# A change to a kernel

A Trainium2 kernel in Tile for eight cores. Each change is traced through the code before it is run; then its result is given, and at the end why.

## The reference

~~~python
import numpy as np
import jax
import jax.numpy as jnp
def _softmax(x, axis=-1):
    return jax.nn.softmax(x, axis=axis)
def _gelu(x):
    return jax.nn.gelu(x, approximate=True)
def _silu(x):
    return jax.nn.silu(x)
def _sigmoid(x):
    return jax.nn.sigmoid(x)
def _layernorm(x, axis=-1, eps=1e-05):
    m = jnp.mean(x, axis=axis, keepdims=True)
    v = jnp.var(x, axis=axis, keepdims=True)
    return (x - m) / jnp.sqrt(v + eps)
def _scatter_add(tgt, idx, src, axis=0):
    return tgt.at[idx].add(src)
def _segment_sum(src, seg, n):
    return jax.ops.segment_sum(src, seg, n)
kernel_name = 'mk_seq_postln_d1_jaxref_r8_19f16a'
def setup_float32(seed: int=0):
    np.random.seed(seed)
    _w = jnp.asarray
    def _L0_attn_setup():
        import jax, jax.numpy as jnp
        import numpy as np
        EMBED_DIM = 128
        key = jax.random.key(0)
        ks = jax.random.split(key, 9)
        B, S, D = (4, 512, EMBED_DIM)
        s = 1.0 / np.sqrt(D)
        inp = {'x': jax.random.normal(ks[0], (B, S, D), dtype=jnp.float32)}
        names = ['q', 'k', 'v', 'out']
        for i, n in enumerate(names):
            inp[f'w_{n}'] = jax.random.uniform(ks[1 + 2 * i], (D, D), jnp.float32, -s, s)
            inp[f'b_{n}'] = jax.random.uniform(ks[2 + 2 * i], (D,), jnp.float32, -s, s)
        return inp
    _L0_attn_in = _L0_attn_setup()
    def _L0_ffn_setup():
        import jax, jax.numpy as jnp
        import numpy as np
        IN_DIM = 128
        HIDDEN = 128
        OUT_DIM = 128
        NUM_EXPERTS = 16
        TOP_K = 2
        ROUTER_TEMP = 1.0
        LN_EPS = 1e-05
        def _layernorm(h, g, b):
            mu = jnp.mean(h, axis=-1, keepdims=True)
            var = jnp.mean(jnp.square(h - mu), axis=-1, keepdims=True)
            return (h - mu) * jax.lax.rsqrt(var + LN_EPS) * g + b
        key = jax.random.key(0)
        ks = jax.random.split(key, 8)
        s_in = 1.0 / np.sqrt(IN_DIM)
        s_h = 1.0 / np.sqrt(HIDDEN)
        x = jax.random.normal(ks[0], (4, 256, IN_DIM), dtype=jnp.float32)
        Wr = jax.random.uniform(ks[1], (IN_DIM, NUM_EXPERTS), jnp.float32, -s_in, s_in)
        br = jax.random.uniform(ks[2], (NUM_EXPERTS,), jnp.float32, -s_in, s_in)
        W1 = jax.random.uniform(ks[3], (NUM_EXPERTS, IN_DIM, HIDDEN), jnp.float32, -s_in, s_in)
        b1 = jax.random.uniform(ks[4], (NUM_EXPERTS, HIDDEN), jnp.float32, -s_in, s_in)
        g1 = jnp.ones((NUM_EXPERTS, HIDDEN), jnp.float32)
        be1 = jnp.zeros((NUM_EXPERTS, HIDDEN), jnp.float32)
        W2 = jax.random.uniform(ks[5], (NUM_EXPERTS, HIDDEN, OUT_DIM), jnp.float32, -s_h, s_h)
        b2 = jax.random.uniform(ks[6], (NUM_EXPERTS, OUT_DIM), jnp.float32, -s_h, s_h)
        return {'x': x, 'Wr': Wr, 'br': br, 'W1': W1, 'b1': b1, 'g1': g1, 'be1': be1, 'W2': W2, 'b2': b2}
    _L0_ffn_in = _L0_ffn_setup()
    _d = {'L0_attn_x': _L0_attn_in['x'], 'L0_attn_w_q': _L0_attn_in['w_q'], 'L0_attn_b_q': _L0_attn_in['b_q'], 'L0_attn_w_k': _L0_attn_in['w_k'], 'L0_attn_b_k': _L0_attn_in['b_k'], 'L0_attn_w_v': _L0_attn_in['w_v'], 'L0_attn_b_v': _L0_attn_in['b_v'], 'L0_attn_w_out': _L0_attn_in['w_out'], 'L0_attn_b_out': _L0_attn_in['b_out'], 'L0_ffn_Wr': _L0_ffn_in['Wr'], 'L0_ffn_br': _L0_ffn_in['br'], 'L0_ffn_W1': _L0_ffn_in['W1'], 'L0_ffn_b1': _L0_ffn_in['b1'], 'L0_ffn_g1': _L0_ffn_in['g1'], 'L0_ffn_be1': _L0_ffn_in['be1'], 'L0_ffn_W2': _L0_ffn_in['W2'], 'L0_ffn_b2': _L0_ffn_in['b2']}
    _x0 = _d['L0_attn_x']
    _d['L0_attn_x'] = jax.random.normal(jax.random.fold_in(jax.random.key(0), 1), (8, 1024, 128), dtype=_x0.dtype)
    del _x0
    return _d
def reference_float32(L0_attn_x, L0_attn_w_q, L0_attn_b_q, L0_attn_w_k, L0_attn_b_k, L0_attn_w_v, L0_attn_b_v, L0_attn_w_out, L0_attn_b_out, L0_ffn_Wr, L0_ffn_br, L0_ffn_W1, L0_ffn_b1, L0_ffn_g1, L0_ffn_be1, L0_ffn_W2, L0_ffn_b2):
    def _L0_attn_ref(x, w_q, b_q, w_k, b_k, w_v, b_v, w_out, b_out):
        import jax, jax.numpy as jnp
        import numpy as np
        EMBED_DIM = 128
        D = x.shape[-1]
        scaling = 1.0 / jnp.sqrt(jnp.asarray(D, x.dtype))
        q = jnp.einsum('bsd,ed->bse', x, w_q) + b_q
        k = jnp.einsum('bsd,ed->bse', x, w_k) + b_k
        v = jnp.einsum('bsd,ed->bse', x, w_v) + b_v
        scores = jnp.einsum('bqd,bkd->bqk', q, k) * scaling
        attn = jax.nn.softmax(scores, axis=-1)
        out = jnp.einsum('bqk,bkd->bqd', attn, v)
        return jnp.einsum('bsd,ed->bse', out, w_out) + b_out
    def _L0_ffn_ref(x, Wr, br, W1, b1, g1, be1, W2, b2):
        import jax, jax.numpy as jnp
        import numpy as np
        IN_DIM = 128
        HIDDEN = 128
        OUT_DIM = 128
        NUM_EXPERTS = 16
        TOP_K = 2
        ROUTER_TEMP = 1.0
        LN_EPS = 1e-05
        def _layernorm(h, g, b):
            mu = jnp.mean(h, axis=-1, keepdims=True)
            var = jnp.mean(jnp.square(h - mu), axis=-1, keepdims=True)
            return (h - mu) * jax.lax.rsqrt(var + LN_EPS) * g + b
        orig_shape = x.shape[:-1]
        x_flat = x.reshape(-1, x.shape[-1])
        logits = (x_flat @ Wr + br) / max(ROUTER_TEMP, 1e-06)
        probs = jax.nn.softmax(logits, axis=-1)
        topk_w, topk_idx = jax.lax.top_k(probs, TOP_K)
        topk_w = topk_w / jnp.clip(jnp.sum(topk_w, axis=-1, keepdims=True), 1e-09)
        h = jnp.einsum('nc,ech->neh', x_flat, W1) + b1
        h = _layernorm(h, g1, be1)
        h = jax.nn.gelu(h, approximate=False)
        expert_out = jnp.einsum('neh,eho->neo', h, W2) + b2
        sel = jnp.take_along_axis(expert_out, topk_idx[:, :, None], axis=1)
        y_flat = jnp.sum(sel * topk_w[:, :, None], axis=1)
        return y_flat.reshape(*orig_shape, y_flat.shape[-1])
    x = L0_attn_x
    x = _layernorm(x + _L0_attn_ref(x, L0_attn_w_q, L0_attn_b_q, L0_attn_w_k, L0_attn_b_k, L0_attn_w_v, L0_attn_b_v, L0_attn_w_out, L0_attn_b_out), axis=-1)
    x = _layernorm(x + _L0_ffn_ref(x, L0_ffn_Wr, L0_ffn_br, L0_ffn_W1, L0_ffn_b1, L0_ffn_g1, L0_ffn_be1, L0_ffn_W2, L0_ffn_b2), axis=-1)
    return x
_drawn_inputs = setup_float32
def setup_float32(seed=0):
    import zlib
    import numpy as np
    out = dict(_drawn_inputs(seed))
    spreads = {'L0_ffn_g1': (1.0, 0.2), 'L0_ffn_be1': (0.0, 0.292)}
    factors = {'L0_attn_b_q': 21.397, 'L0_attn_b_k': 64.0}
    for name, (base, spread) in spreads.items():
        noise = np.random.default_rng([zlib.crc32(name.encode()), seed]).standard_normal(out[name].shape)
        drawn = base * np.exp(spread * noise) if base else spread * noise
        out[name] = jnp.asarray(drawn.astype(out[name].dtype))
    for name, factor in factors.items():
        out[name] = (out[name] * factor).astype(out[name].dtype)
    return out
def setup_inputs():
    return {k: jnp.asarray(v).astype(jnp.bfloat16) for k, v in setup_float32(0).items()}
def reference(**inputs):
    out = reference_float32(**{k: v.astype(jnp.float32) for k, v in inputs.items()})
    return jax.tree.map(lambda v: v.astype(jnp.bfloat16), out)
~~~

## The kernel

This version passes the check below.

~~~python
import concourse.tile as tile
import concourse.bass as bass
from concourse import mybir
dt = mybir.dt
AF = mybir.ActivationFunctionType
ALU = mybir.AluOpType
AX = mybir.AxisListType
BF = dt.bfloat16
F32 = dt.float32
I32 = dt.int32
ISQ = 1.0 / (128.0 ** 0.5)
BETA = 0.25
def input_shard_spec():
    return {"L0_attn_x": (("core_a", "core_b", "hbm"), None, None)}
def kernel(tc, ins, outs):
    nc = tc.nc
    V, S, G, T = nc.vector, nc.scalar, nc.gpsimd, nc.tensor
    out = outs[0]
    PS = bass.MemoryType.PSUM
    with (
        tc.tile_pool(name="c", bufs=1) as c,
        tc.tile_pool(name="w", bufs=6) as wk,
        tc.tile_pool(name="ck", bufs=6) as ck,
        tc.tile_pool(name="s", bufs=6) as sm,
        tc.tile_pool(name="pq", bufs=5, space=PS) as pq,
        tc.tile_pool(name="ph", bufs=3, space=PS) as ph,
    ):
        ET = mybir.EngineType
        with tc.manual_schedule(engines={ET.PE, ET.Activation, ET.DVE, ET.Pool}):
            zero = c.tile([128, 512], BF, name="zero")
            V.memset(zero[:], 0.0)
            fb = ph.tile([128, 512], F32, name="h")
            for _ in range(8):
                T.matmul(fb[:], zero[:, 0:128], zero[:], start=True, stop=True)
            xb = c.tile([128, 8, 128], BF, name="xb")
            nc.sync.dma_start(out=xb[:], in_=ins["L0_attn_x"][0].rearrange("(p t) c -> p t c", t=8))
            wl = {}
            for n, e in (("k", S), ("q", S), ("v", nc.sync), ("out", S)):
                wl[n] = c.tile([128, 128], BF, name="w" + n)
                e.dma_start(out=wl[n][:], in_=ins["L0_attn_w_" + n][:, :])
            bq = c.tile([128, 1], BF, name="bq")
            nc.sync.dma_start(out=bq[:], in_=ins["L0_attn_b_q"][:].unsqueeze(1))
            wr = c.tile([128, 16], BF, name="wr")
            nc.sync.dma_start(out=wr[:], in_=ins["L0_ffn_Wr"][:, :])
            w1 = c.tile([128, 16, 128], BF, name="w1")
            nc.sync.dma_start(out=w1[:], in_=ins["L0_ffn_W1"][:].rearrange("e c h -> c e h"))
            bv = c.tile([128, 1], BF, name="bv")
            nc.sync.dma_start(out=bv[:], in_=ins["L0_attn_b_v"][:].unsqueeze(1))
            boc = c.tile([128, 1], BF, name="boc")
            nc.sync.dma_start(out=boc[:], in_=ins["L0_attn_b_out"][:].unsqueeze(1))
            w2 = c.tile([128, 16, 128], BF, name="w2")
            nc.sync.dma_start(out=w2[:], in_=ins["L0_ffn_W2"][:].rearrange("e h o -> h e o"))
            b1 = c.tile([16, 128], BF, name="b1")
            nc.sync.dma_start(out=b1[:], in_=ins["L0_ffn_b1"][:, :])
            be = c.tile([128, 128], BF, name="be")
            G.memset(be[:], 0.0)
            nc.sync.dma_start(out=be[0:16], in_=ins["L0_ffn_be1"][:, :])
            b2 = c.tile([128, 128], BF, name="b2")
            G.memset(b2[:], 0.0)
            nc.sync.dma_start(out=b2[0:16], in_=ins["L0_ffn_b2"][:, :])
            brb = c.tile([128, 16], BF, name="brb")
            nc.sync.dma_start(out=brb[:], in_=ins["L0_ffn_br"][:].partition_broadcast(128))
            gb = c.tile([128, 8, 128], BF, name="gb")
            gv = ins["L0_ffn_g1"][:].rearrange("(j two) h -> two j h", two=2)
            nc.sync.dma_start(out=gb[0:64], in_=gv[0].partition_broadcast(64))
            nc.sync.dma_start(out=gb[64:128], in_=gv[1].partition_broadcast(64))
            ir = c.tile([128, 128], dt.int16, name="ir")
            G.iota(ir[:], pattern=[[1, 128]], base=0, channel_multiplier=0)
            ipi = c.tile([128, 1], dt.int16, name="ipi")
            G.iota(ipi[:], pattern=[[0, 1]], base=0, channel_multiplier=1)
            ip = c.tile([128, 1], F32, name="ip")
            V.tensor_copy(ip[:], ipi[:])
            idn = c.tile([128, 128], BF, name="idn")
            V.tensor_scalar(idn[:], ir[:], ip[:], None, ALU.is_equal)
            Gc = c.tile([128, 144], BF, name="Gc")
            V.tensor_scalar(Gc[:, 0:128], idn[:], -1.0 / 128, None, ALU.add)
            cen = Gc[:, 0:128]
            tri = c.tile([128, 128], BF, name="tri")
            V.tensor_scalar(tri[:], ir[:], ip[:], None, ALU.is_ge)
            iA = c.tile([128, 40, 16], BF, name="iA")
            irb = ir[:, 0:40].unsqueeze(2).to_broadcast([128, 40, 16])
            V.tensor_scalar(iA[:], irb, 1.0, None, ALU.add)
            iB = c.tile([128, 40, 16], BF, name="iB")
            V.tensor_scalar(iB[:], irb, -1.0, 40.0, ALU.mult, ALU.add)
            b1s = c.tile([1, 128], BF, name="b1s")
            V.memset(b1s[:], 1.0 / (128 * BETA))
            nbeta = c.tile([128, 1], F32, name="nbeta")
            V.memset(nbeta[:], -BETA)
            Mall = c.tile([128, 8, 16], BF, name="Mall")
            one = c.tile([128, 128], BF, name="one")
            G.memset(one[:], 1.0)
            n40 = c.tile([128, 1], F32, name="n40")
            n24 = c.tile([128, 128], BF, name="n24")
            G.memset(n24[:], -24.0 / 128)
            xs2 = c.tile([128, 9], F32, name="xs2")
            uz = c.tile([128, 9], BF, name="uz")
            z4 = c.tile([128, 1], F32, name="z4")
            safe = c.tile([128, 1], F32, name="safe")
            fl = c.tile([128, 1], F32, name="fl")
            fi = c.tile([128, 1], I32, name="fi")
            evf = c.tile([128, 8, 1], F32, name="evf")
            WTs = []
            for h in range(2):
                WTs.append(c.tile([128, 4, 128], BF, name=f"WT{h}"))
                G.memset(WTs[h][:], 0.0)
            nh = c.tile([128, 16], F32, name="nh")
            G.memset(nh[:], -0.5)
            D = []
            for i in range(8):
                d = c.tile([128, 64, 16], BF, name=f"D{i}")
                dw = c.tile([128, 16, 64], BF, name=f"DW{i}")
                D.append((d, dw))
            def rsq_steps(v, n, E, y, scale=1.0 / 128):
                u = sm.tile([128, n], F32, name="rsu")
                return [
                    lambda: G.tensor_scalar(u[:], v, scale, 1e-5, ALU.mult, ALU.add),
                    lambda: G.tensor_tensor(y, u[:], nh[:, 0:n], ALU.pow),
                ]
            def weave(*lists):
                for k in range(max(len(x) for x in lists)):
                    for x in lists:
                        if k < len(x):
                            x[k]()
            def fill(ps, n):
                for _ in range(n):
                    T.matmul(ps, zero[:, 0:128], zero[:, 0:ps.shape[-1]], start=True, stop=True, skip_group_check=True)
            for i in range(8):
                dw = D[i][1]
                G.memset(dw[:, :, 40:64] if i % 2 == 0 else dw[:, :, 0:24], 0.0)
            ind = c.tile([128, 16, 64], BF, name="ind")
            V.tensor_copy(ind[:], idn[:, 0:16].unsqueeze(2).to_broadcast([128, 16, 64]))
            indf = ind[:].rearrange("p a b -> p (a b)")
            Va = c.tile([128, 8, 145], BF, name="Va")
            G.memset(Va[:, :, 144:145], 1.0)
            p0 = pq.tile([128, 512], F32, name="q")
            T.matmul(p0[:, 0:128], wl["q"][:], wl["k"][:], start=True, stop=True)
            T.matmul(p0[:, 128:129], wl["k"][:], bq[:], start=True, stop=True)
            T.matmul(p0[0:1, 256:384], bq[:], wl["k"][:], start=True, stop=True)
            Mb = c.tile([128, 128], BF, name="Mb")
            S.mul(Mb[:], p0[:, 0:128], ISQ)
            cr = c.tile([1, 128], BF, name="cr")
            S.mul(cr[:], p0[0:1, 256:384], ISQ / 8)
            cq = c.tile([128, 1], F32, name="cq")
            S.mul(cq[:], p0[:, 128:129], ISQ)
            jg = c.tile([128, 8, 128], BF, name="jg")
            V.tensor_tensor(jg[:], xb[:], xb[:], ALU.mult)
            V.tensor_reduce(xs2[:, 0:8], jg[:], AX.X, ALU.add)
            G.tensor_scalar(xs2[:, 0:8], xs2[:, 0:8], 64.0, 12800.0, ALU.add, ALU.min)
            G.tensor_scalar(xs2[:, 0:8], xs2[:, 0:8], 1.0 / 128, None, ALU.mult)
            for k in range(4):
                o = uz if k == 3 else xs2
                G.tensor_tensor(o[:, 0:8], xs2[:, 0:8], xs2[:, 0:8], ALU.mult)
            xTp = pq.tile([128, 8, 128], BF, name="q")
            for t in range(8):
                T.transpose(xTp[:, t], xb[:, t], idn[:])
            T.matmul(p0[:, 384:512], Mb[:], Mb[:], start=True, stop=False)
            T.matmul(p0[:, 384:512], cr[:], cr[:], start=False, stop=True)
            S.activation(p0[:, 0:128], p0[:, 384:512], AF.Square, accum_out=xs2[:, 8:9])
            S.activation(xs2[:, 8:9], xs2[:, 8:9], AF.Square)
            S.activation(uz[:, 8:9], xs2[:, 8:9], AF.Square)
            xT = c.tile([128, 8, 128], BF, name="xT")
            V.tensor_copy(xT[:, 0:4], xTp[:, 0:4])
            V.tensor_copy(xT[:, 4:8], xTp[:, 4:8])
            xTf = xT[:].rearrange("p a b -> p (a b)")
            qT = c.tile([128, 1024], BF, name="qT")
            for i in range(2):
                qp = pq.tile([128, 512], F32, name="q")
                T.matmul(qp[:], Mb[:], xTf[:, i * 512:(i + 1) * 512], start=True, stop=True)
                if i == 0:
                    S.activation(qT[:, 0:512], qp[:], AF.Identity, bias=cq[:])
                    kp = ph.tile([128, 512], F32, name="h")
                    for t in range(8):
                        T.matmul(kp[:, 0:1], one[:], uz[:, t:t + 1], start=(t == 0), stop=(t == 7))
                    T.matmul(kp[:, 1:2], one[:], uz[:, 8:9], start=True, stop=True)
                    V.tensor_scalar(z4[:], kp[:, 1:2], 1e-35, None, ALU.add)
                    V.tensor_scalar(safe[:], kp[:, 0:1], z4[:], (80.0 / 128) ** 16 / 128 ** 3, ALU.mult, ALU.is_le)
                else:
                    V.tensor_scalar(qT[:, 512:1024], qp[:], cq[:], safe[:], ALU.add, ALU.mult)
            PT = c.tile([128, 8, 1024], BF, name="PT")
            scn = [0]
            def scores(n):
                for _ in range(min(n, 16 - scn[0])):
                    k = scn[0]
                    scn[0] += 1
                    h, kb = k // 8, k % 8
                    sp = ph.tile([128, 512], F32, name="h")
                    T.matmul(sp[:], xT[:, kb], qT[:, h * 512:(h + 1) * 512], start=True, stop=True)
                    S.activation(PT[:, kb, h * 512:(h + 1) * 512], sp[:], AF.Exp, scale=1.0 if h else safe[:])
            w1c = c.tile([128, 16, 128], BF, name="w1c")
            wm1 = c.tile([128, 16], F32, name="wm1")
            f1 = c.tile([128, 16, 64], F32, name="wf1")
            f2 = c.tile([128, 16, 32], F32, name="wf2")
            f3 = c.tile([128, 16, 16], F32, name="wf3")
            def w1_sums():
                G.tensor_tensor(f1[:], w1[:, :, 0:64], w1[:, :, 64:128], ALU.add)
                G.tensor_tensor(f2[:], f1[:, :, 0:32], f1[:, :, 32:64], ALU.add)
                G.tensor_tensor(f3[:], f2[:, :, 0:16], f2[:, :, 16:32], ALU.add)
                V.tensor_reduce(wm1[:], f3[:], AX.X, ALU.add)
                bm = c.tile([16, 1], F32, name="bm1")
                bc = c.tile([16, 128], BF, name="b1c")
                V.tensor_reduce(bm[:], b1[:], AX.X, ALU.add)
                V.tensor_scalar(bm[:], bm[:], 1.0 / 128, None, ALU.mult)
                V.tensor_scalar(bc[:], b1[:], bm[:], None, ALU.subtract)
                nc.sync.dma_start(out=b1r[:], in_=bc[:])
                G.tensor_scalar(wm1[:], wm1[:], 1.0 / 128, None, ALU.mult)
            def w1_sub(*kk):
                if 0 in kk:
                    G.tensor_scalar(n40[:], safe[:], -1040.0, 1000.0, ALU.mult, ALU.add)
                for k in kk:
                    ks = slice(4 * k, 4 * k + 4)
                    G.tensor_tensor(w1h[:, ks], w1[:, ks], wm1[:, ks].unsqueeze(2).to_broadcast([128, 4, 128]), ALU.subtract)
            w1h = c.tile([128, 16, 128], BF, name="w1h")
            b1r = c.tile([1, 16, 128], BF, name="b1r")
            def centre_w1(k):
                ks = slice(4 * k, 4 * k + 4)
                wp = pq.tile([128, 4, 128], F32, name="q")
                T.matmul(wp[:], cen, w1h[:, ks], start=True, stop=False)
                T.matmul(wp[:], b1s[:], b1r[:, ks], start=False, stop=True)
                S.copy(w1c[:, ks], wp[:])
            scores(3)
            p1 = pq.tile([128, 512], F32, name="q")
            T.matmul(p1[:, 0:16], cen, wr[:], start=True, stop=True)
            V.tensor_copy(Gc[:, 128:144], p1[:, 0:16])
            wrl = c.tile([128, 16], BF, name="wrl")
            V.tensor_tensor(wrl[:], p1[:, 0:16], Gc[:, 128:144], ALU.subtract)
            scores(1)
            p2 = pq.tile([128, 512], F32, name="q")
            T.matmul(p2[:, 0:144], wl["out"][:], Gc[:], start=True, stop=True)
            wo2 = c.tile([128, 144], BF, name="wo2")
            V.tensor_copy(wo2[:], p2[:, 0:144])
            scores(1)
            p3 = pq.tile([128, 512], F32, name="q")
            T.matmul(p3[:, 0:144], wl["v"][:], wo2[:], start=True, stop=True)
            T.matmul(p3[:, 144:288], bv[:].to_broadcast([128, 128]), wo2[:], start=True, stop=False)
            T.matmul(p3[:, 144:288], boc[:].to_broadcast([128, 128]), Gc[:], start=False, stop=True)
            Ua = c.tile([128, 144], BF, name="Ua")
            V.tensor_copy(Ua[:], p3[:, 0:144])
            bo = c.tile([128, 144], F32, name="bo")
            V.tensor_copy(bo[:], p3[:, 144:288])
            scores(1)
            for h in range(3):
                n = (3, 3, 2)[h]
                vp = pq.tile([128, 512], F32, name="q")
                for i in range(n):
                    T.matmul(vp[:, i * 144:(i + 1) * 144], xT[:, 3 * h + i], Ua[:], start=True, stop=True)
                V.tensor_tensor(Va[:, 3 * h:3 * h + n, 0:144], vp[:, 0:n * 144].rearrange("p (a b) -> p a b", b=144),
                                bo[:].unsqueeze(1).to_broadcast([128, n, 144]), ALU.add)
                scores(1)
            xc = c.tile([128, 8, 144], F32, name="xc")
            for h in range(3):
                n = (3, 3, 2)[h]
                rp = pq.tile([128, 512], F32, name="q")
                for i in range(n):
                    T.matmul(rp[:, i * 144:(i + 1) * 144], xT[:, 3 * h + i], Gc[:], start=True, stop=True)
                    T.matmul(rp[:, i * 144 + 128:(i + 1) * 144], xT[:, 3 * h + i], wrl[:], start=False, stop=True,
                             skip_group_check=True)
                V.tensor_copy(xc[:, 3 * h:3 * h + n], rp[:, 0:n * 144].rearrange("p (a b) -> p a b", b=144))
            br = c.tile([128, 16], F32, name="br")
            V.scalar_tensor_tensor(br[:], ir[:, 0:16], -1e-6, brb[:], ALU.mult, ALU.add)
            x1 = c.tile([128, 8, 128], BF, name="x1")
            R = [dict() for _ in range(4)]
            A = [dict() for _ in range(2)]
            def av_tile(h, i, sc=False):
                if i == 0:
                    A[h]["za"] = wk.tile([128, 4, 144], F32, name="za", bufs=2)
                    A[h]["ri"] = sm.tile([128, 4], F32, name="ri")
                    A[h]["vs"] = sm.tile([128, 4], F32, name="vs")
                av = pq.tile([128, 512], F32, name="q")
                t = 4 * h + i
                o = 0
                for kb in range(8):
                    T.matmul(av[:, o:o + 145], PT[:, kb, t * 128:(t + 1) * 128], Va[:, kb], start=(kb == 0), stop=(kb == 7))
                    if kb == 3 and sc:
                        scores(1)
                if sc:
                    scores(1)
                A[h][i] = av
            def av_z(h, i):
                za, ri, vs, av = A[h]["za"], A[h]["ri"], A[h]["vs"], A[h][i]
                t = 4 * h + i
                o = 0
                jk = wk.tile([128, 128], BF, name="jv")
                return [
                    lambda: V.reciprocal(ri[:, i:i + 1], av[:, o + 144:o + 145]),
                    lambda: V.scalar_tensor_tensor(za[:, i], av[:, o:o + 144], ri[:, i:i + 1], xc[:, t], ALU.mult, ALU.add),
                    lambda: V.tensor_tensor_reduce(jk[:], za[:, i, 0:128], za[:, i, 0:128], 1.0, 0.0, ALU.mult, ALU.add,
                                                   vs[:, i:i + 1]),
                ]
            def rt_n(h):
                A[h]["rs"] = sm.tile([128, 4], F32, name="rs")
                return rsq_steps(A[h]["vs"][:], 4, V, A[h]["rs"][:])
            def rt_l(h, nf=0):
                za, rs = A[h]["za"], A[h]["rs"]
                l = sm.tile([128, 4, 16], F32, name="l")
                m8 = sm.tile([128, 4, 8], F32, name="m8")
                M = Mall[:, 4 * h:4 * h + 4]
                def xn(i):
                    V.tensor_scalar(x1[:, 4 * h + i], za[:, i, 0:128], rs[:, i:i + 1], BETA, ALU.mult, ALU.add)
                V.tensor_tensor(l[:], za[:, :, 128:144], rs[:].unsqueeze(2).to_broadcast([128, 4, 16]), ALU.mult)
                xn(0)
                V.tensor_tensor(l[:], l[:], br[:].unsqueeze(1).to_broadcast([128, 4, 16]), ALU.add)
                xn(1)
                for i in range(4):
                    V.max(m8[:, i], l[:, i])
                xn(2)
                V.tensor_tensor(M, l[:], m8[:, :, 1:2].to_broadcast([128, 4, 16]), ALU.is_ge)
                cp = pq.tile([128, 512], F32, name="q")
                fill(cp[:], nf)
                T.matmul(cp[:, 0:64], tri[:], M.rearrange("p a b -> p (a b)"), start=True, stop=True)
                xn(3)
                ex = sm.tile([128, 4, 16], F32, name="ex")
                V.tensor_tensor(ex[:], l[:], m8[:, :, 0:1].to_broadcast([128, 4, 16]), ALU.subtract)
                S.activation(ex[:], ex[:], AF.Exp)
                if h:
                    S.activation(jg[0:1, 0, 0:1], jg[0:1, 0, 0:1], AF.Gelu)
                pm = sm.tile([128, 4, 16], BF, name="pm")
                V.tensor_tensor(pm[:], cp[:, 0:64].rearrange("p (a b) -> p a b", a=4), M, ALU.mult)
                A[h].update(M=M, ex=ex, pm=pm)
                for g in (2 * h, 2 * h + 1):
                    R[g]["dd"] = [D[2 * g], D[2 * g + 1]]
            def win(i):
                return slice(0, 40) if i % 2 == 0 else slice(24, 64)
            def rt_d(h, i):
                io = iA if i % 2 == 0 else iB
                V.tensor_tensor(D[4 * h + i][0][:, win(i)], io[:], A[h]["pm"][:, i].unsqueeze(1).to_broadcast([128, 40, 16]),
                                ALU.is_equal)
            def rt_w(h):
                ex, M = A[h]["ex"], A[h]["M"]
                zs = sm.tile([128, 4], F32, name="zs")
                W = sm.tile([128, 4, 16], BF, name="W")
                A[h]["W"] = W
                for g in (2 * h, 2 * h + 1):
                    R[g]["W"] = W[:, 2 * (g % 2):2 * (g % 2) + 2]
                return [
                    lambda: V.tensor_tensor(ex[:], ex[:], M, ALU.mult),
                    lambda: V.tensor_reduce(zs[:], ex[:], AX.X, ALU.add),
                    lambda: V.tensor_scalar(zs[:], zs[:], 1e-9, None, ALU.max),
                    lambda: V.reciprocal(zs[:], zs[:]),
                    lambda: V.tensor_tensor(W[:], ex[:], zs[:].unsqueeze(2).to_broadcast([128, 4, 16]), ALU.mult),
                ]
            def rt_wt(h):
                wt = pq.tile([16, 4, 128], BF, name="q")
                for i in range(4):
                    T.transpose(wt[:, i], A[h]["W"][:, i], idn[:])
                WT = WTs[h]
                S.copy(WT[0:16], wt[:])
                R[2 * h]["WT"] = WT[:, 0:2]
                R[2 * h + 1]["WT"] = WT[:, 2:4]
            def rt_dw(h, i, E=G):
                d, dw = D[4 * h + i]
                E.tensor_tensor(dw[:, :, win(i)], d[:, win(i)].rearrange("p s e -> p e s"),
                                A[h]["W"][:, i].unsqueeze(2).to_broadcast([128, 16, 40]), ALU.mult)
            def ct(g):
                th = []
                for i in range(2):
                    cps = pq.tile([128, 8, 128], BF, name="q")
                    dwf = R[g]["dd"][i][1][:].rearrange("p a b -> p (a b)")
                    for j in range(8):
                        T.transpose(cps[:, j], dwf[:, j * 128:(j + 1) * 128], idn[:])
                    C = ck.tile([128, 8, 128], BF, name="C")
                    R[g]["C%d" % i] = C
                    if True:
                        th.append(lambda C=C, cps=cps: V.tensor_copy(C[:], cps[:]))
                return th
            def check():
                k = pq.tile([128, 512], F32, name="q")
                Mv = Mall[:].rearrange("p (g i) e -> p i g e", i=2)
                T.matmul(k[:, 0:128], one[:], Mall[:].rearrange("p a b -> p (a b)"), start=True, stop=True)
                for i in range(2):
                    T.matmul(k[:, 128:192], one[:], Mv[:, i], start=(i == 0), stop=False)
                T.matmul(k[:, 128:192], n24[:], one[:, 0:64], start=False, stop=True)
                jk = wk.tile([128, 192], BF, name="jf", bufs=1)
                S.activation(jk[:], k[:, 0:192], AF.Relu, bias=n40[:], accum_out=fl[:])
                cc.remote_dma_broadcast_einops(evf[:], fl[:], remote_sem=cc.sems[4], repeat="R p f -> S p R f")
                cc.wait_inc(cc.sems[4], 16, acquire=[evf[:]])
            def anyflag():
                G.tensor_tensor(fs[:, 0:4], evf[:, 0:4, 0], evf[:, 4:8, 0], ALU.add)
                G.tensor_tensor(fs[:, 0:2], fs[:, 0:2], fs[:, 2:4], ALU.add)
                G.tensor_tensor(fs[:, 0:1], fs[:, 0:1], fs[:, 1:2], ALU.add)
                G.tensor_scalar(fi[:], fs[:, 0:1], 0.5, None, ALU.is_gt)
            fs = c.tile([128, 4], F32, name="fs")
            os = x1
            evs = c.tile([128, 8, 1024], BF, name="evs")
            def slow():
                gT = c.tile([128, 16], BF, name="gT")
                bT = c.tile([128, 16], BF, name="bT")
                for d, n in ((gT, "g1"), (bT, "be1")):
                    nc.sync.dma_start(out=d[:], in_=ins["L0_ffn_" + n][:, :].rearrange("e h -> h e"))
                gF = c.tile([128, 16], F32, name="gF")
                bF = c.tile([128, 16], F32, name="bF")
                V.tensor_copy(gF[:], gT[:])
                V.tensor_copy(bF[:], bT[:])
                with tc.For_i(0, 8, 1) as t:
                    P = wk.tile([128, 1024], BF, name="sP", bufs=1)
                    mx = sm.tile([128, 3], F32, name="smx", bufs=1)
                    sp = []
                    for i in range(2):
                        sp.append(ph.tile([128, 512], F32, name="h"))
                        T.matmul(sp[i][:], qT[:, bass.ds(t * 128, 128)], xTf[:, i * 512:(i + 1) * 512], start=True, stop=True)
                        V.tensor_reduce(mx[:, i:i + 1], sp[i][:], AX.X, ALU.max)
                    V.tensor_tensor(mx[:, 2:3], mx[:, 0:1], mx[:, 1:2], ALU.max)
                    V.tensor_scalar(mx[:, 2:3], mx[:, 2:3], -1.0, None, ALU.mult)
                    for i in range(2):
                        S.activation(P[:, i * 512:(i + 1) * 512], sp[i][:], AF.Exp, bias=mx[:, 2:3])
                    pp = pq.tile([128, 8, 128], BF, name="q")
                    for kb in range(8):
                        T.transpose(pp[:, kb], P[:, kb * 128:(kb + 1) * 128], idn[:])
                    Pt = wk.tile([128, 8, 128], BF, name="sPt", bufs=1)
                    V.tensor_copy(Pt[:], pp[:])
                    av = pq.tile([128, 512], F32, name="q")
                    for kb in range(8):
                        T.matmul(av[:, 0:145], Pt[:, kb], Va[:, kb], start=(kb == 0), stop=(kb == 7))
                    z = wk.tile([128, 144], F32, name="sz", bufs=1)
                    q = sm.tile([128, 4], F32, name="sq", bufs=1)
                    jk = wk.tile([128, 128], F32, name="sjk", bufs=1)
                    V.reciprocal(q[:, 0:1], av[:, 144:145])
                    V.scalar_tensor_tensor(z[:], av[:, 0:144], q[:, 0:1], xc[:, bass.ds(t, 1)].rearrange("p a b -> p (a b)"),
                                           ALU.mult, ALU.add)
                    V.tensor_tensor_reduce(jk[:], z[:, 0:128], z[:, 0:128], 1.0, 0.0, ALU.mult, ALU.add, q[:, 1:2])
                    weave(rsq_steps(q[:, 1:2], 1, V, q[:, 2:3]))
                    y1 = wk.tile([128, 128], BF, name="sy", bufs=1)
                    V.tensor_scalar(y1[:], z[:, 0:128], q[:, 2:3], BETA, ALU.mult, ALU.add)
                    l = sm.tile([128, 16], F32, name="sl", bufs=1)
                    m8 = sm.tile([128, 8], F32, name="sm8", bufs=1)
                    M = sm.tile([128, 16], F32, name="sM", bufs=1)
                    W = sm.tile([128, 16], F32, name="sW", bufs=1)
                    Wb = sm.tile([128, 16], BF, name="sWb", bufs=1)
                    V.scalar_tensor_tensor(l[:], z[:, 128:144], q[:, 2:3], br[:], ALU.mult, ALU.add)
                    V.max(m8[:], l[:])
                    V.tensor_scalar(M[:], l[:], m8[:, 1:2], None, ALU.is_ge)
                    V.tensor_scalar(l[:], l[:], m8[:, 0:1], None, ALU.subtract)
                    S.activation(W[:], l[:], AF.Exp)
                    V.tensor_tensor(W[:], W[:], M[:], ALU.mult)
                    V.tensor_reduce(q[:, 3:4], W[:], AX.X, ALU.add)
                    V.tensor_scalar(q[:, 3:4], q[:, 3:4], 1e-9, None, ALU.max)
                    V.reciprocal(q[:, 3:4], q[:, 3:4])
                    V.tensor_scalar(W[:], W[:], q[:, 3:4], None, ALU.mult)
                    V.tensor_copy(Wb[:], W[:])
                    tp = pq.tile([128, 2, 128], BF, name="q")
                    T.transpose(tp[:, 0], y1[:], idn[:])
                    T.transpose(tp[0:16, 1], Wb[:], idn[:])
                    yT = wk.tile([128, 128], BF, name="syT", bufs=1)
                    WT = wk.tile([16, 128], BF, name="sWT", bufs=1)
                    V.tensor_copy(yT[:], tp[:, 0])
                    V.tensor_copy(WT[:], tp[0:16, 1])
                    ac = pq.tile([128, 512], F32, name="q")
                    T.matmul(ac[:, 0:128], idn[:], y1[:], start=True, stop=False)
                    T.matmul(ac[:, 0:128], WT[:], b2[0:16], start=False, stop=True)
                    acc = wk.tile([128, 128], F32, name="sac", bufs=1)
                    V.tensor_copy(acc[:], ac[:, 0:128])
                    hs = PT[:, 0:4].rearrange("p a b -> p (a b)").bitcast(F32).rearrange("p (a b) -> p a b", a=16)
                    hb = w1h
                    hv = sm.tile([128, 2, 16], F32, name="shv", bufs=1)
                    for j in range(4):
                        hp = pq.tile([128, 4, 128], F32, name="q")
                        T.matmul(hp[:], yT[:], w1c[:, 4 * j:4 * j + 4], start=True, stop=True)
                        V.tensor_copy(hs[:, 4 * j:4 * j + 4], hp[:])
                    for e in range(16):
                        V.tensor_tensor_reduce(jk[:], hs[:, e], hs[:, e], 1.0, 0.0, ALU.mult, ALU.add, hv[:, 0, e:e + 1])
                    weave(rsq_steps(hv[:, 0], 16, V, hv[:, 1]))
                    V.tensor_tensor(hb[:], hs, hv[:, 1].unsqueeze(2).to_broadcast([128, 16, 128]), ALU.mult)
                    ag = w1
                    for j in range(2):
                        up = pq.tile([128, 8, 128], BF, name="q")
                        for e in range(8):
                            T.transpose(up[:, e], hb[:, 8 * j + e], idn[:])
                        for e in range(8 * j, 8 * j + 8):
                            S.activation(ag[:, e], up[:, e - 8 * j], AF.Gelu, bias=bF[:, e:e + 1], scale=gF[:, e:e + 1])
                    for j in range(4):
                        yp = pq.tile([128, 4, 128], F32, name="q")
                        for e in range(4):
                            T.matmul(yp[:, e], ag[:, 4 * j + e], w2[:, 4 * j + e], start=True, stop=True)
                        for e in range(4):
                            V.scalar_tensor_tensor(acc[:], yp[:, e], W[:, 4 * j + e:4 * j + e + 1], acc[:], ALU.mult, ALU.add)
                    st = sm.tile([128, 6], F32, name="sst", bufs=1)
                    mv = sm.tile([128, 3], F32, name="smv", bufs=1)
                    V.bn_stats(st[:], acc[:])
                    V.bn_aggr(mv[:, 0:2], st[:])
                    weave(rsq_steps(mv[:, 1:2], 1, V, mv[:, 2:3], 1.0))
                    V.tensor_scalar(os[:, bass.ds(t, 1)].rearrange("p a b -> p (a b)"), acc[:], mv[:, 0:1], mv[:, 2:3],
                                    ALU.subtract, ALU.mult)
                cc.remote_dma_broadcast_einops(evs[:], os[:].rearrange("p a b -> p (a b)"), remote_sem=cc.sems[5],
                                               repeat="R p f -> S p R f")
                cc.wait_inc(cc.sems[5], 16, acquire=[evs[:]])
                nc.sync.dma_start(out=out[:, :, :].rearrange("r (p t) c -> p r (t c)", t=8), in_=evs[:])
            U8 = [dict() for _ in range(8)]
            def dis(u):
                g, hb = u // 2, u % 2
                dd = R[g]["dd"]
                e = slice(8 * hb, 8 * hb + 8)
                xp = pq.tile([128, 8, 64], F32, name="q")
                T.matmul(xp[:, :, 0:40], x1[:, 2 * g], dd[0][0][:, 0:40, e].rearrange("p s e -> p e s"), start=True, stop=True)
                T.matmul(xp[:, :, 24:64], x1[:, 2 * g + 1], dd[1][0][:, 24:64, e].rearrange("p s e -> p e s"), start=False, stop=True,
                         skip_group_check=True)
                xg = wk.tile([128, 8, 64], BF, name="xg")
                if u == 5:
                    V.tensor_copy(xg[:], xp[:])
                else:
                    S.copy(xg[:], xp[:])
                U8[u]["xg"] = xg
            def first(u, nf=0):
                hb = u % 2
                xg = U8[u]["xg"]
                hp = ph.tile([128, 4, 128], F32, name="h")
                fill(hp[:].rearrange("p a b -> p (a b)"), nf)
                for j in range(4):
                    for q in range(2):
                        T.matmul(hp[64 * q:64 * q + 64, j], xg[:, 2 * j + q], w1c[:, 8 * hb + 2 * j + q], start=True,
                                 stop=True, tile_position=(0, 64 * q), skip_group_check=True)
                hv = sm.tile([128, 4], F32, name="hv")
                for j in range(4):
                    jk = wk.tile([128, 128], BF, name="jk")
                    S.activation(jk[:], hp[:, j], AF.Square, accum_out=hv[:, j:j + 1])
                U8[u]["hv"] = hv
                U8[u]["hp"] = hp
            def newton(u):
                U8[u]["hr"] = sm.tile([128, 4], F32, name="hr")
                return rsq_steps(U8[u]["hv"][:], 4, V, U8[u]["hr"][:])
            def norm(u):
                hb = u % 2
                hn = wk.tile([128, 4, 128], BF, name="hn", bufs=3)
                hg = wk.tile([128, 4, 128], BF, name="hg")
                U8[u]["hg"] = hg
                return [
                    lambda: V.tensor_tensor(hn[:], U8[u]["hp"][:], U8[u]["hr"][:].unsqueeze(2).to_broadcast([128, 4, 128]),
                                            ALU.mult),
                    lambda: V.tensor_tensor(hg[:], hn[:], gb[:, 4 * hb:4 * hb + 4], ALU.mult),
                ]
            def act(u, nf=0):
                hb = u % 2
                hg = U8[u]["hg"]
                up = pq.tile([128, 512], F32, name="q")
                fill(up[:], nf)
                T.matmul(up[:], be[:], indf[:, hb * 512:(hb + 1) * 512], start=True, stop=True)
                for j in range(4):
                    T.matmul(up[:, j * 128:(j + 1) * 128], hg[:, j], idn[:], start=False, stop=True, skip_group_check=True)
                ag = wk.tile([128, 512], BF, name="ag")
                S.activation(ag[:], up[:], AF.Gelu)
                U8[u]["ag"] = ag
            def second(u, nf=0):
                g, hb = u // 2, u % 2
                ag = U8[u]["ag"]
                yp = pq.tile([128, 4, 128], F32, name="q")
                fill(yp[:].rearrange("p a b -> p (a b)"), nf)
                for j in range(4):
                    for q in range(2):
                        T.matmul(yp[64 * q:64 * q + 64, j], ag[:, (2 * j + q) * 64:(2 * j + q + 1) * 64],
                                 w2[:, 8 * hb + 2 * j + q], start=True, stop=True, tile_position=(0, 64 * q),
                                 skip_group_check=True)
                yg = wk.tile([128, 4, 128], BF, name="yg")
                S.copy(yg[:], yp[:])
                R[g]["yg%d" % hb] = yg
            def fin(g, nf=0):
                st = sm.tile([128, 2, 6], F32, name="st")
                mv = sm.tile([128, 2, 2], F32, name="mv")
                op = pq.tile([128, 512], F32, name="q")
                th = []
                fill(op[:], nf)
                for i in range(2):
                    o = op[:, i * 128:(i + 1) * 128]
                    T.matmul(o, idn[:], x1[:, 2 * g + i], start=True, stop=False)
                    T.matmul(o, R[g]["WT"][:, i], b2[:], start=False, stop=False)
                    for j in range(8):
                        T.matmul(o, R[g]["C%d" % i][:, j], R[g]["yg%d" % (j // 4)][:, j % 4], start=False, stop=(j == 7))
                    th.append(lambda i=i, o=o: V.bn_stats(st[:, i], o))
                for i in range(2):
                    th.append(lambda i=i: V.bn_aggr(mv[:, i], st[:, i]))
                R[g]["fin"] = (op, mv)
                return th
            def fnewton(g):
                R[g]["r2"] = sm.tile([128, 2], F32, name="r2")
                return rsq_steps(R[g]["fin"][1][:, :, 1], 2, V, R[g]["r2"][:], 1.0)
            def send(g):
                op, mv = R[g]["fin"]
                r2 = R[g]["r2"]
                osb = wk.tile([128, 2, 128], BF, name="osb")
                for i in range(2):
                    V.tensor_scalar(osb[:, i], op[:, i * 128:(i + 1) * 128], mv[:, i, 0:1], r2[:, i:i + 1], ALU.subtract,
                                    ALU.mult)
                cc.remote_dma_broadcast_einops(ev[g][:], osb[:].rearrange("p a b -> p (a b)"), remote_sem=cc.sems[g],
                                               repeat="R p f -> S p R f")
                cc.wait_inc(cc.sems[g], 16, acquire=[ev[g][:]])
                nc.sync.dma_start(out=out[:, :, :].rearrange("r (p t) c -> p r t c", t=8)[:, :, 2 * g:2 * g + 2],
                                  in_=ev[g][:].rearrange("p r (t c) -> p r t c", t=2))
            ev = [c.tile([128, 8, 256], BF, name=f"ev{g}") for g in range(4)]
            with tc.collective(replica_groups=[list(range(8))], shared_outs=[e[:] for e in ev] + [evf[:], evs[:]], sems=6) as cc:
                for i in range(4):
                    av_tile(0, i, sc=(scn[0] < 16))
                    weave(av_z(0, i))
                    if i == 0:
                        w1_sums()
                        w1_sub(0, 1)
                scores(16 - scn[0])
                weave(rt_n(0))
                w1_sub(2, 3)
                av_tile(1, 0)
                av_tile(1, 1)
                centre_w1(0)
                centre_w1(1)
                av_tile(1, 2)
                av_tile(1, 3)
                weave(av_z(1, 0), av_z(1, 1))
                rt_l(0)
                rt_d(0, 0)
                rt_d(0, 1)
                centre_w1(2)
                centre_w1(3)
                dis(0)
                dis(1)
                weave(rt_w(0), av_z(1, 2), av_z(1, 3))
                weave(rt_n(1))
                first(0)
                first(1)
                rt_d(0, 2)
                rt_d(0, 3)
                rt_l(1)
                weave(newton(0))
                weave(newton(1))
                rt_dw(0, 1)
                weave(norm(0))
                dis(2)
                dis(3)
                weave(norm(1))
                rt_d(1, 0)
                rt_d(1, 1)
                rt_dw(0, 0, V)
                weave(rt_w(1))
                for u in range(8):
                    if u < 6:
                        first(u + 2)
                        weave(newton(u + 2))
                    act(u)
                    if u % 2 == 0 and u >= 2:
                        send(u // 2 - 2) if u >= 4 else None
                    if u:
                        second(u - 1)
                    if u in (1, 3, 4, 6):
                        weave(ct(u // 2))
                    if u < 4:
                        dis(u + 4)
                    if u == 4:
                        check()
                    if u == 1:
                        rt_wt(0)
                    if u == 2:
                        rt_wt(1)
                    if u == 0:
                        rt_dw(0, 3)
                        rt_d(1, 2)
                        rt_d(1, 3)
                    if u == 1:
                        rt_dw(0, 2, V)
                        rt_dw(1, 1)
                    if u == 2:
                        rt_dw(1, 0, V)
                        rt_dw(1, 3)
                    if u == 3:
                        rt_dw(1, 2, V)
                    if u < 6:
                        weave(norm(u + 2))
                    if u % 2 == 1 and u >= 3:
                        weave(fin(u // 2 - 1))
                        weave(fnewton(u // 2 - 1))
                anyflag()
                second(7)
                send(2)
                weave(fin(3))
                weave(fnewton(3))
                send(3)
                flag = nc.values_load(fi[0:1, 0:1], min_val=0, max_val=1)
                with tc.If(flag > 0):
                    slow()
~~~

## The check

Each version is built for the chip and then run in the instruction-level simulator with its race detector on. The run must end, and the outputs must be finite and agree with the reference within bounds. A version can fail by a data race, a semaphore race, a deadlock, NaN or inf, wrong values, a read of memory that it has not written, or a refusal by the build. The simulator fills memory that was never written with NaN and refuses most reads of bytes that still belong to an earlier tile. Tile gives a tile its slot at its first write; tiles of one tag take their slots in the order in which the code first writes them, while other ready work may be reordered; a deadlock over slots is found when the kernel is built.

## Change 1, to the kernel above

~~~diff
--- before.py
+++ after.py
@@ -173,7 +173,7 @@
                         T.matmul(kp[:, 0:1], one[:], uz[:, t:t + 1], start=(t == 0), stop=(t == 7))
                     T.matmul(kp[:, 1:2], one[:], uz[:, 8:9], start=True, stop=True)
                     V.tensor_scalar(z4[:], kp[:, 1:2], 1e-35, None, ALU.add)
-                    V.tensor_scalar(safe[:], kp[:, 0:1], z4[:], (80.0 / 128) ** 16 / 128 ** 3, ALU.mult, ALU.is_le)
+                    V.tensor_scalar(safe[:], kp[:, 0:1], z4[:], (20.0 / 128) ** 16 / 128 ** 3, ALU.mult, ALU.is_le)
                 else:
                     V.tensor_scalar(qT[:, 512:1024], qp[:], cq[:], safe[:], ALU.add, ALU.mult)
             PT = c.tile([128, 8, 1024], BF, name="PT")
@@ -390,6 +390,9 @@
                 bF = c.tile([128, 16], F32, name="bF")
                 V.tensor_copy(gF[:], gT[:])
                 V.tensor_copy(bF[:], bT[:])
+                qp = pq.tile([128, 512], F32, name="q")
+                T.matmul(qp[:], Mb[:], xTf[:, 512:1024], start=True, stop=True)
+                V.tensor_scalar(qT[:, 512:1024], qp[:], cq[:], None, ALU.add)
                 with tc.For_i(0, 8, 1) as t:
                     P = wk.tile([128, 1024], BF, name="sP", bufs=1)
                     mx = sm.tile([128, 3], F32, name="smx", bufs=1)
~~~

### Trace

1. The hunks.
 - Hunk 1 changes the constant in the `safe` comparison from `(80.0/128)**16/128**3` to `(20.0/128)**16/128**3`. It touches `safe`, and through it `qT`, the Exp scale, `n40` and `fl`.
 - Hunk 2, in `slow()` before the loop, adds one PSUM tile of tag `q` ([128,512] F32, one bank), one matmul from `Mb` and `xTf[:, 512:1024]`, and one VectorE write of `qT[:, 512:1024]`.

2. Does the new constant flip `safe`? The old right side is 5.4e-4/2.1e6 = 2.6e-10. The new one is 4^16 = 4.3e9 times smaller, about 6.0e-20, still a normal fp32. Left side, tokens: `xs2` is (|x|²+64)/128, near 1.5 with spread 0.125, raised to the 16th power. Its mean is about 1400, so 1024 tokens give `kp[:,0]` near 1.5e6.

3. Left side, weights. Weights have variance 1/384, so entries of `Mb` have variance about 6.8e-6, and the trace of MbᵀMb is about 0.11. Its squared Frobenius norm with the `cr` part is about 3.5e-4, or 2.7e-6 per row. The fourth power summed over 128 rows is about 7e-21, or more with uneven rows. The product is at least about 1e-14: below 2.6e-10, far above 6e-20. So `safe` goes from 1 to 0 on every core.

4. Does the fast path stay finite at `safe`=0? For h=0, Exp has `scale=safe[:]`, giving exp(0)=1. For h=1, `qT` was multiplied by 0, again giving 1. `PT` is all ones, the sum column is 1024, and its reciprocal is finite. Skewed routing drops entries outside the 40-slot windows, whose remainder was memset. No NaN arises.

5. Is `slow()` entered everywhere? `n40` = 0·(-1040)+1000 = 1000, so Relu with this bias gives a positive `fl`. Each core receives all eight values in `evf`, the sum exceeds 0.5, and `fi`=1. All cores take the same branch, so `cc.sems[5]` gets its senders on each. No core waits alone.

6. Would `qT` still hold zeros in its second half? Fast code wrote `ALU.add, ALU.mult` with `safe`=0. The new lines recompute MbᵀxT for columns 512 to 1023 and add `cq`, the formula of the first half. `Mb`, `xT` and `cq` are bufs=1 tiles, untouched since. The matmul fills exactly 512 fp32, one bank. VectorE reads PSUM and a [128,1] F32 scalar and writes SBUF, which is legal. Tile orders the overwrite after the score matmuls and before the loop's reads. This question closes in favour of the change.

7. Slots: `q` has five. `qp` is released after its VectorE read, before the loop; `op` of `fin(3)` is released after `send(3)`. In the loop at most a few `q` tiles live together, each read soon after its write. No hold crosses an iteration.

8. The loop now runs for t=0, 4, 7: `qT` columns 0, 512, 896. Scores are [query, key], row maximum subtracted, P transposed, then multiplied by `Va`, whose column 144 is one. `xc[:, t]` is the same tile's rows. LayerNorm uses 1/128 and 1e-5, and `y1` carries BETA, as `w1c` with `b1s` expects.

9. Experts: `hs` aliases `PT[:,0:4]`, 4096 bf16 = 2048 fp32 = 16×128, with `PT` dead. `hb` is `w1h`, dead after `centre_w1`; `ag` is `w1`, also dead. `gF` and `bF` are per hidden partition, matching the transposed `up`. `acc` starts as y1 plus the weighted `b2`; BETA leaves with the last mean. Values match the reference.

10. Stale reads? `tp[0:16,1]` is written and only those rows are read. `x1` is overwritten after `fin` has read it, and all eight slices are written before the broadcast. `evs` receives eight slots and is acquired by a wait for 16 on its own semaphore.

11. Output: the `send` DMAs and the later `evs` DMA write the same `out` bytes. The Trainium skill says same-queue DMAs are not ordered without a completion wait. Tile generates the semaphores for tracked accesses, and the loop's back edge drains and barriers between them. The printed lines show no uncovered pair.

12. Forecast: the slow path is certain to run and its arithmetic holds. The riskiest new access is the `qT` rewrite, closed by its placement before the loop and Tile's tracking. The residue of risk lies in the branch with its loop and collective, now executed.

Verdict before the run: it passes the check (chance of passing: 77 in 100).

### Result

The version passed the check.

## Why change 1 passed

A near version gave wrong values:

~~~text
AssertionError: relative error 3.567121e-02 > 2e-2
assert 0.0356712083592487 < 0.02
~~~

From that version to this one:

~~~diff
--- before.py
+++ after.py
@@ -391,4 +391,7 @@
                 V.tensor_copy(gF[:], gT[:])
                 V.tensor_copy(bF[:], bT[:])
+                qp = pq.tile([128, 512], F32, name="q")
+                T.matmul(qp[:], Mb[:], xTf[:, 512:1024], start=True, stop=True)
+                V.tensor_scalar(qT[:, 512:1024], qp[:], cq[:], None, ALU.add)
                 with tc.For_i(0, 8, 1) as t:
                     P = wk.tile([128, 1024], BF, name="sP", bufs=1)
~~~

The lowered constant makes `safe` 0, so every core enters `slow()`. The place that could most easily break is the second half of `qT`: the fast path wrote it with `V.tensor_scalar(qT[:, 512:1024], qp[:], cq[:], safe[:], ALU.add, ALU.mult)`, which is zero when `safe` is 0, while the first half carries no `safe` factor (there it sits in the Exp scale). `slow()` reads `qT[:, bass.ds(t * 128, 128)]` for all eight t, so t = 4 to 7 would see zero queries.

The line that keeps it right is `V.tensor_scalar(qT[:, 512:1024], qp[:], cq[:], None, ALU.add)`, fed by `T.matmul(qp[:], Mb[:], xTf[:, 512:1024], start=True, stop=True)`; both stand before the loop.

The near version lacks exactly these three lines. Zero queries give equal scores, so half of each core's tokens got uniform attention: finite and wrong, which is its relative error of 3.567121e-02 against 2e-2. No run shows the per-tile error; that it lies in t = 4 to 7 follows from the code. The deciding rule, that a recomputing path must restore what the flag zeroed, comes from the code.

The trace in hindsight. Step 6 decided it: it asked whether `qT` still held zeros and followed the new write. Step 3's "Frobenius norm with the `cr` part is about 3.5e-4" holds: `b_q` is scaled by 21.397, so bq·wk entries have variance near 128·(458/384)/384 ≈ 0.4, and the entries of `cr`, scaled by `ISQ / 8`, have variance about 5e-5. The outer product of `cr` then adds about (128·5e-5)² ≈ 4e-5 to the roughly 3e-4 of the Mb term, with a cross term of a few 1e-5, so the left side stays near 1e-14 and `safe` is 0 by a wide margin. The pass settles the doubt of step 12 about the branch, loop and collective in the simulator. Step 11 rests on Tile's tracking of the two `out` writes, which the pass supports there only; on a chip, not run.

To carry over. When a change sends a kernel onto its fallback, check every buffer the fallback reuses for a factor the flag has already multiplied in, as `qT` has in one half only.
